# Gated cross-attention, top-2 expert routing, second cross-attention and fp8-scaled linear layer

A Trainium2 kernel in Tile, and a series of changes to it. Each change is traced through the code, then its result is given.

The kernel takes 2048 tokens in four groups of 512. `attend0` does the first cross-attention, picks two of twelve experts per token and scatters the normalised rows by expert into the DRAM tile `rows`. A loop over 39 blocks of 128 rows gathers them into four rotating `xb` buffers, runs two matmul layers with weights chosen by a register, and stores the results in `made`; picks of a null expert read the normalised row kept in the tail of `made`. `attend1` gathers both picks back into the residual `xs` and does the second attention, and a last loop applies a linear layer on values rounded to an fp8 grid. Dependencies between tile accesses supply the semaphores; only the TensorE order of the expert loop is fixed by hand.

## The inputs

The reference program's inputs, by name, type and shape:

~~~text
x: float32 [8, 256, 256]
ctx_512: float32 [8, 120, 128]
g_xattn: float32 [2]
g_ffn: float32 [2]
L0_xattn_Wq: float32 [256, 256]
L0_xattn_bq: float32 [256]
L0_xattn_Wk: float32 [128, 256]
L0_xattn_bk: float32 [256]
L0_xattn_Wv: float32 [128, 256]
L0_xattn_bv: float32 [256]
L0_ffn_gate_w: float32 [12, 256]
L0_ffn_expert_bias: float32 [12]
L0_ffn_w1: float32 [8, 512, 256]
L0_ffn_w2: float32 [8, 256, 512]
L1_xattn_Wq: float32 [256, 256]
L1_xattn_bq: float32 [256]
L1_xattn_Wk: float32 [128, 256]
L1_xattn_bk: float32 [256]
L1_xattn_Wv: float32 [128, 256]
L1_xattn_bv: float32 [256]
L1_xattn_Wo: float32 [256, 256]
L1_xattn_bo: float32 [256]
L1_ffn_weight: float32 [256, 256]
L1_ffn_bias: float32 [256]
~~~

## The kernel

This version passes the check below.

~~~python
import math
from contextlib import ExitStack
import concourse.bass as bass
import concourse.tile as tile
from concourse import bass_isa, mybir
from concourse.masks import make_identity
from concourse._compat import with_exitstack
F32 = mybir.dt.float32
BF16 = mybir.dt.bfloat16
I32 = mybir.dt.int32
AF = mybir.ActivationFunctionType
ALU = mybir.AluOpType
AX = mybir.AxisListType
P = 128
B, S, D = 8, 256, 256
SK, KD = 120, 128
DC = D // P
NT = 4
G = NT * P
NG = B * S // G
BG = G // S
TB = S // P
NE, NZ, DFF = 8, 4, 512
ET = NE + NZ
FC = DFF // P
H, DK = 16, 16
HC = P // DK
EPS = 1e-5
FP8_MAX = 448.0
T = B * S
ROOM = T
NB = (2 * T + NE * (P - 1)) // P
FAR = 1 << 15
@with_exitstack
def flamingo_gated(ctx: ExitStack, tc: tile.TileContext, a: dict, out: bass.AP):
    nc = tc.nc
    PSUM = bass.MemoryType.PSUM
    const = ctx.enter_context(tc.tile_pool(name="const", bufs=1))
    wts = ctx.enter_context(tc.tile_pool(name="wts", bufs=1))
    res = ctx.enter_context(tc.tile_pool(name="res", bufs=1))
    moe = ExitStack()
    wexp = moe.enter_context(tc.tile_pool(name="wexp", bufs=1, side="right"))
    work = ctx.enter_context(tc.tile_pool(name="work", bufs=2))
    small = ctx.enter_context(tc.tile_pool(name="small", bufs=3))
    first_ps = ExitStack()
    ps = first_ps.enter_context(tc.tile_pool(name="ps", bufs=1, space=PSUM))
    first = ExitStack()
    att0 = first.enter_context(tc.tile_pool(name="att0", bufs=2))
    dram = ctx.enter_context(tc.tile_pool(name="dram", bufs=1, space=bass.MemoryType.DRAM))
    rows = dram.tile([NE * ROOM, D], I32, name="rows")
    made = dram.tile([NB * P + T, D], F32, name="made")
    def big(name):
        return ps.tile([P, 2, 512], F32, tag="big", bufs=3, name=name)
    def one(name, shape=(P, 512), dtype=F32):
        return ps.tile(list(shape), dtype, tag="one", bufs=2, name=name)
    xs = []
    x_in = a["x"].rearrange("b s d -> (b s) d")
    for g in range(NG):
        xs.append(res.tile([P, NT, D], F32, name=f"x_{g}"))
    def load_x(g):
        nc.sync.dma_start(
            out=xs[g],
            in_=x_in[g * G : (g + 1) * G, :].rearrange("(c p) d -> p c d", p=P),
        )
    def load_rows(name, key, cols, pool=wts):
        n = a[key].shape[0] // P
        t = pool.tile([P, n, cols], F32, name=name, bufs=1)
        nc.sync.dma_start(out=t, in_=a[key].rearrange("(c p) e -> p c e", p=P))
        return t
    def load_col(name, key):
        t = const.tile([P, DC], F32, name=name)
        with nc.allow_non_contiguous_dma(reason="a bias of 256 words, once"):
            nc.gpsimd.dma_start(out=t, in_=a[key].rearrange("(c p) -> p c", p=P))
        return t
    def load_row(name, t, key):
        nc.gpsimd.dma_start(out=t, in_=a[key].partition_broadcast(t.shape[0]))
    load_x(0)
    ctxT = att0.tile([P, B * SK], F32, name="ctxT", bufs=1)
    nc.sync.dma_start(out=ctxT, in_=a["ctxT"])
    wk = att0.tile([P, 2, D], F32, name="wk", bufs=1)
    wv = att0.tile([P, 2, D], F32, name="wv", bufs=1)
    for i in range(2):
        nc.sync.dma_start(out=wk[:, i, :], in_=a[f"L{i}_xattn_Wk"])
        nc.sync.dma_start(out=wv[:, i, :], in_=a[f"L{i}_xattn_Wv"])
    wq0 = load_rows("wq0", "L0_xattn_Wq", D, att0)
    for g in range(1, NG):
        load_x(g)
    gate = load_rows("gate", "gate_wT", ET)
    w1 = wexp.tile([P, NE, DC * DFF], F32, name="w1")
    w2 = wexp.tile([P, NE, FC * D], F32, name="w2")
    for e in range(NE):
        nc.sync.dma_start(
            out=w1[:, e, :].rearrange("p (c f) -> p c f", c=DC),
            in_=a["w1T"][e].rearrange("(c p) f -> p c f", p=P),
        )
        nc.sync.dma_start(
            out=w2[:, e, :].rearrange("p (c d) -> p c d", c=FC),
            in_=a["w2T"][e].rearrange("(c p) d -> p c d", p=P),
        )
    wq1 = load_rows("wq1", "L1_xattn_Wq", D)
    wo1 = load_rows("wo1", "L1_xattn_Wo", D)
    wf = load_rows("wf", "ffn_wT", D)
    bq = [load_col(f"bq{i}", f"L{i}_xattn_bq") for i in range(2)]
    bk = [load_col(f"bk{i}", f"L{i}_xattn_bk") for i in range(2)]
    gt = const.tile([P, 4], F32, name="gt")
    load_row("gx", gt[:, 0:2], "g_xattn")
    load_row("gf", gt[:, 2:4], "g_ffn")
    bv = const.tile([SK, 2, D], F32, name="bv")
    for i in range(2):
        load_row("bv", bv[:, i, :], f"L{i}_xattn_bv")
    ebias = const.tile([P, ET], F32, name="ebias")
    load_row("ebias", ebias, "L0_ffn_expert_bias")
    bo = const.tile([P, D], F32, name="bo")
    load_row("bo", bo, "L1_xattn_bo")
    bf = const.tile([P, D], F32, name="bf")
    load_row("bf", bf, "L1_ffn_bias")
    ident = const.tile([P, P], F32, name="ident")
    make_identity(nc, ident)
    identb = const.tile([P, P], BF16, name="identb")
    nc.vector.tensor_copy(identb, ident)
    mhalf = const.tile([P, NT], F32, name="mhalf")
    nc.gpsimd.memset(mhalf, -0.5)
    hmask = const.tile([P, HC], F32, name="hmask")
    nc.gpsimd.memset(hmask, 1.0)
    nc.gpsimd.affine_select(
        out=hmask, in_=hmask, compare_op=ALU.is_ge, fill=0.0, base=0,
        pattern=[[-DK, HC]], channel_multiplier=1,
    )
    nc.gpsimd.affine_select(
        out=hmask, in_=hmask, compare_op=ALU.is_ge, fill=0.0, base=DK - 1,
        pattern=[[DK, HC]], channel_multiplier=-1,
    )
    place_i = const.tile([P, ET], I32, name="place_i")
    nc.gpsimd.iota(place_i, pattern=[[1, ET]], base=-ET, channel_multiplier=0)
    place = const.tile([P, ET], F32, name="place")
    nc.vector.tensor_copy(place, place_i)
    def counted(name, shape, *patterns):
        t = const.tile([P, *shape], F32, name=name)
        ti = const.tile([P, *shape], I32, name=f"{name}_i")
        for part, pattern, base, by in patterns:
            nc.gpsimd.iota(ti[..., part], pattern=pattern, base=base, channel_multiplier=by)
        nc.vector.tensor_copy(t, ti)
        return t
    where = counted(
        "where", (T // P, ET),
        (slice(0, NE), [[0, T // P], [ROOM, NE]], 0, 0),
        (slice(NE, ET), [[P, T // P], [0, NZ]], FAR + NB * P, 1),
    )
    room = counted("room", (NE,), (slice(0, NE), [[ROOM, NE]], 0, 0))
    block = counted("block", (NB,), (slice(0, NB), [[1, NB]], 0, 0))
    block_row = counted("block_row", (NB,), (slice(0, NB), [[P, NB]], 0, 1))
    before_f = const.tile([P, P], F32, name="before_f")
    nc.gpsimd.memset(before_f, 1.0)
    nc.gpsimd.affine_select(
        out=before_f, in_=before_f, compare_op=ALU.is_ge, fill=0.0, base=-1,
        pattern=[[1, P]], channel_multiplier=-1,
    )
    before = const.tile([P, P], BF16, name="before")
    nc.vector.tensor_copy(before, before_f)
    every = const.tile([P, P], BF16, name="every")
    nc.gpsimd.memset(every, 1.0)
    earlier = const.tile([P, NE, NE], F32, name="earlier")
    nc.gpsimd.memset(earlier, 1.0)
    nc.gpsimd.affine_select(
        out=earlier, in_=earlier, compare_op=ALU.is_ge, fill=0.0, base=-1,
        pattern=[[1, NE], [-1, NE]], channel_multiplier=0,
    )
    chosen = const.tile([P, T // P + 1, NE], BF16, name="chosen")
    nc.gpsimd.memset(chosen[:, 0, :], 0.0)
    tg = const.tile([P, 4], F32, name="tg")
    nc.scalar.activation(tg, gt, AF.Tanh)
    g_x = [tg[:, 0:1], tg[:, 1:2]]
    g_f = [tg[:, 2:3], tg[:, 3:4]]
    kT = [
        pool.tile([P, DC, B * SK], F32, name=f"kT{i}", bufs=1)
        for i, pool in enumerate((att0, res))
    ]
    KN = B * SK // 2
    for i in range(2):
        for ec in range(DC):
            pk = big(f"pk_{i}_{ec}")
            for n in range(2):
                nc.tensor.matmul(
                    pk[:, n, :KN], wk[:, i, ec * P : (ec + 1) * P],
                    ctxT[:, n * KN : (n + 1) * KN], start=True, stop=True,
                )
            nc.vector.tensor_scalar(
                kT[i][:, ec, :].rearrange("p (n k) -> p n k", n=2), pk[:, :, :KN],
                bk[i][:, ec : ec + 1], None, ALU.add,
            )
    v0 = att0.tile([SK, B, D], F32, name="v0", bufs=1)
    v1 = res.tile([SK, B, H, DK + 1], F32, name="v1")
    nc.gpsimd.memset(v1[:, :, :, DK : DK + 1], 1.0)
    for b in range(B):
        pv = one(f"pv_{b}")
        nc.tensor.matmul(
            pv[:SK, :], ctxT[:, b * SK : (b + 1) * SK], wv.rearrange("p i e -> p (i e)"),
            start=True, stop=True,
        )
        nc.vector.tensor_tensor(v0[:, b, :], pv[:SK, :D], bv[:, 0, :], ALU.add)
        nc.vector.tensor_tensor(
            v1[:, b, :, 0:DK], pv[:SK, D:].rearrange("p (h k) -> p h k", h=H),
            bv[:, 1, :].rearrange("p (h k) -> p h k", h=H), ALU.add,
        )
    def layernorm(x, dst, name):
        st = small.tile([P, NT, 6], F32, tag="ln_st", name=f"st_{name}")
        mv = small.tile([P, NT, 2], F32, tag="ln_mv", name=f"mv_{name}")
        for c in range(NT):
            nc.vector.bn_stats(st[:, c, :], x[:, c, :])
            nc.vector.bn_aggr(mv[:, c, :], st[:, c, :])
        ve = small.tile([P, NT], F32, tag="ln_ve", name=f"ve_{name}")
        nc.vector.tensor_scalar(ve, mv[:, :, 1], EPS, None, ALU.add)
        rstd = small.tile([P, NT], F32, tag="ln_rs", name=f"rs_{name}")
        nc.gpsimd.tensor_tensor(rstd, ve, mhalf, ALU.pow)
        for c in range(NT):
            nc.vector.tensor_scalar(
                dst[:, c, :], x[:, c, :], mv[:, c, 0:1], rstd[:, c : c + 1],
                ALU.subtract, ALU.mult,
            )
    def transposed(src, dst, name):
        pt = big(f"pt_{name}")
        for dc in range(DC):
            for c in range(NT):
                nc.tensor.transpose(
                    pt[:, dc, c * P : (c + 1) * P], src[:, c, dc * P : (dc + 1) * P], ident
                )
        nc.scalar.copy(dst, pt)
    def queries(w, b, xT, name):
        pq = big(f"pq_{name}")
        qT = work.tile([P, DC, G], F32, tag="qT", name=f"qT_{name}", bufs=4)
        for ec in range(DC):
            for dc in range(DC):
                nc.tensor.matmul(
                    pq[:, ec, :], w[:, dc, ec * P : (ec + 1) * P], xT[:, dc, :],
                    start=(dc == 0), stop=(dc == DC - 1),
                )
            nc.scalar.activation(
                qT[:, ec, :], pq[:, ec, :], AF.Identity, bias=b[:, ec : ec + 1]
            )
        return qT
    def fp8_scale(most, name):
        al = small.tile([P, 1], F32, tag="q_all", name=f"al_{name}")
        nc.gpsimd.partition_all_reduce(al, most, P, bass_isa.ReduceOp.max)
        s = const.tile([P, 1], F32, name=f"s_{name}")
        nc.vector.tensor_scalar(al, al, 1e-12, None, ALU.max)
        nc.vector.reciprocal(s, al)
        nc.vector.tensor_scalar(s, s, FP8_MAX, FP8_MAX, ALU.mult, ALU.min)
        inv = const.tile([P, 1], F32, name=f"inv_{name}")
        nc.vector.reciprocal(inv, s)
        return s, inv
    def quantised(pool, src, s, dst, n, name):
        y = pool.tile([P, n], F32, tag="q_y", name=f"qy_{name}")
        m = pool.tile([P, n], F32, tag="q_m", name=f"qm_{name}")
        nc.vector.tensor_scalar(y, src, s, FP8_MAX, ALU.mult, ALU.min)
        nc.vector.tensor_scalar(
            m.bitcast(I32), y.bitcast(I32), 0x7F800000, None, ALU.bitwise_and
        )
        nc.vector.tensor_scalar(m, m, 2.0**-6, 1.5 * 2.0**20, ALU.max, ALU.mult)
        nc.vector.scalar_tensor_tensor(y, y, -FP8_MAX, m, ALU.max, ALU.add)
        nc.vector.tensor_tensor(dst, y, m, ALU.subtract)
    wmax = small.tile([P, 1], F32, tag="wmax", name="wmax")
    nc.vector.tensor_reduce(wmax, wf, AX.XY, ALU.max, apply_absolute_value=True)
    s_w, inv_w = fp8_scale(wmax, "w")
    wqT = const.tile([P, DC, D], BF16, name="wqT")
    quantised(
        att0, wf.rearrange("p c e -> p (c e)"), s_w, wqT.rearrange("p c e -> p (c e)"), DC * D, "w"
    )
    picks, spots, shares = [], [], []
    def in_steps(parts):
        live, coming = [], list(parts)
        while live or coming:
            live = coming[:1] + live
            coming = coming[1:]
            live = [part for part in live if next(part, part) is not part]
    def attend0(g):
        x = xs[g]
        xn = work.tile([P, NT, D], F32, tag="xn", bufs=3, name=f"xn_{g}")
        layernorm(x, xn, f"a{g}")
        xT = work.tile([P, DC, G], F32, tag="xT", name=f"xT_{g}")
        transposed(xn, xT, f"a{g}")
        qT = queries(wq0, bq[0], xT, f"a{g}")
        sc = one(f"sc_{g}", (P, NT, SK))
        for c in range(NT):
            b = g * BG + c // TB
            for ec in range(DC):
                nc.tensor.matmul(
                    sc[:, c, :], qT[:, ec, c * P : (c + 1) * P],
                    kT[0][:, ec, b * SK : (b + 1) * SK],
                    start=(ec == 0), stop=(ec == DC - 1),
                )
        nmax = small.tile([P, NT], F32, tag="nmax", name=f"nmax_{g}")
        nc.vector.tensor_reduce(nmax, sc, AX.X, ALU.max, negate=True)
        es = att0.tile([P, NT, SK], F32, tag="es", name=f"es_{g}")
        ssum = small.tile([P, NT], F32, tag="ssum", name=f"ssum_{g}")
        for c in range(NT):
            nc.scalar.activation(
                es[:, c, :], sc[:, c, :], AF.Exp, bias=nmax[:, c : c + 1],
                accum_out=ssum[:, c : c + 1],
            )
        yield
        pe = one(f"pe_{g}", (SK, G))
        for c in range(NT):
            nc.tensor.transpose(pe[:, c * P : (c + 1) * P], es[:, c, :], ident)
        eT = att0.tile([SK, G], F32, tag="eT", name=f"eT_{g}")
        nc.vector.tensor_copy(eT, pe)
        po = big(f"po_{g}").rearrange("p n (c d) -> p (n c) d", d=D)
        for c in range(NT):
            nc.tensor.matmul(
                po[:, c, :], eT[:, c * P : (c + 1) * P], v0[:, g * BG + c // TB, :],
                start=True, stop=True,
            )
        rs = small.tile([P, NT], F32, tag="rs", name=f"rs_{g}")
        nc.vector.reciprocal(rs, ssum)
        nc.vector.tensor_scalar(rs, rs, g_x[0], None, ALU.mult)
        for c in range(NT):
            nc.vector.scalar_tensor_tensor(
                x[:, c, :], po[:, c, :], rs[:, c : c + 1], x[:, c, :], ALU.mult, ALU.add
            )
        xn = work.tile([P, NT, D], F32, tag="xn", bufs=3, name=f"xn2_{g}")
        layernorm(x, xn, f"b{g}")
        yield
        xT = work.tile([P, DC, G], F32, tag="xT", name=f"xnT2_{g}")
        transposed(xn, xT, f"b{g}")
        pl = one(f"pl_{g}", (P, NT, ET))
        for c in range(NT):
            for dc in range(DC):
                nc.tensor.matmul(
                    pl[:, c, :], xT[:, dc, c * P : (c + 1) * P], gate[:, dc, :],
                    start=(dc == 0), stop=(dc == DC - 1),
                )
        def t3(tag):
            return small.tile([P, NT, ET], F32, tag=tag, name=f"{tag}_{g}")
        def t2(tag):
            return small.tile([P, NT], F32, tag=tag, name=f"{tag}_{g}")
        def wide(t):
            return t.unsqueeze(2).to_broadcast([P, NT, ET])
        places = place.unsqueeze(1).to_broadcast([P, NT, ET])
        pick = res.tile([P, NT, 2, ET], F32, name=f"pick_{g}")
        def first_max(lg, n):
            m, at = t2(f"m{n}"), t2(f"at{n}")
            eq, oh = t3(f"eq{n}"), pick[:, :, n - 1, :]
            nc.vector.tensor_reduce(m, lg, AX.X, ALU.max)
            nc.vector.tensor_tensor(eq, lg, wide(m), ALU.is_equal)
            nc.vector.tensor_tensor(eq, eq, places, ALU.mult)
            nc.vector.tensor_reduce(at, eq, AX.X, ALU.min)
            nc.vector.tensor_tensor(oh, places, wide(at), ALU.is_equal)
            return m, oh
        lg = t3("lg")
        nc.vector.tensor_tensor(
            lg, pl, ebias.unsqueeze(1).to_broadcast([P, NT, ET]), ALU.add
        )
        m1, oh1 = first_max(lg, 1)
        lg2 = t3("lg2")
        nc.vector.scalar_tensor_tensor(lg2, oh1, -3.0e38, lg, ALU.mult, ALU.add)
        m2, oh2 = first_max(lg2, 2)
        share = res.tile([P, NT, 2], F32, name=f"share_{g}")
        ed, wa, wb = t2("ed"), share[:, :, 0], share[:, :, 1]
        nc.vector.tensor_tensor(ed, m2, m1, ALU.subtract)
        nc.scalar.activation(ed, ed, AF.Exp)
        nc.vector.tensor_scalar(wa, ed, 1.0, None, ALU.add)
        nc.vector.reciprocal(wa, wa)
        nc.vector.tensor_scalar(wa, wa, g_f[0], None, ALU.mult)
        nc.vector.tensor_tensor(wb, ed, wa, ALU.mult)
        both = small.tile([P, NT, NE], BF16, tag="both", name=f"both_{g}")
        nc.vector.tensor_tensor(both, oh1[:, :, :NE], oh2[:, :, :NE], ALU.add)
        for c in range(NT):
            i = g * NT + c
            nc.vector.tensor_tensor(chosen[:, i + 1, :], chosen[:, i, :], both[:, c, :], ALU.add)
        pr = one(f"pr_{g}", (P, NT, NE))
        nc.tensor.matmul(pr, before, both, start=True, stop=False)
        nc.tensor.matmul(pr, every, chosen[:, g * NT : (g + 1) * NT, :], start=False, stop=True)
        at = where[:, g * NT : (g + 1) * NT, :]
        nc.vector.tensor_tensor(at[:, :, :NE], at[:, :, :NE], pr, ALU.add)
        spot = res.tile([P, NT, 2], F32, name=f"spot_{g}")
        for k in range(2):
            mine = t3("mine")
            nc.vector.tensor_tensor(mine, pick[:, :, k, :], at, ALU.mult)
            nc.vector.tensor_reduce(spot[:, :, k], mine, AX.X, ALU.add)
        to = res.tile([P, NT, 2], I32, name=f"to_{g}")
        nc.vector.tensor_copy(to, spot)
        for c in range(NT):
            for k in range(2):
                ins = nc.gpsimd.indirect_dma_start(
                    out=rows, out_offset=bass.IndirectOffsetOnAxis(ap=to[:, c, k : k + 1], axis=0),
                    in_=xn[:, c, :].bitcast(I32), in_offset=None, bounds_check=NE * ROOM - 1, oob_is_err=False,
                ).ins
                tc.declare_no_dep(ins, group="rows", reason="each row is one pick's")
                tc.add_to_no_dep_group("rows", ins)
        first_row = NB * P + g * G
        nc.sync.dma_start(
            out=made[first_row : first_row + G, :].rearrange("(c p) d -> p c d", p=P), in_=xn
        )
        picks.append(pick)
        spots.append(spot)
        shares.append(share)
    in_steps([attend0(g) for g in range(NG)])
    first.close()
    ex = moe.enter_context(tc.tile_pool(name="ex", bufs=2, side="right"))
    def row_of(name, n=NE, dtype=F32):
        return const.tile([P, n], dtype, name=name)
    pc = one("pc", (P, NE))
    nc.tensor.matmul(pc, every, chosen[:, T // P, :], start=True, stop=True)
    count = row_of("count")
    nc.vector.tensor_copy(count, pc)
    filled_i = row_of("filled_i", dtype=I32)
    nc.vector.tensor_scalar(filled_i, count, float(P - 1), None, ALU.add)
    nc.vector.tensor_scalar(filled_i, filled_i, 7, None, ALU.arith_shift_right)
    filled = row_of("filled")
    nc.vector.tensor_copy(filled, filled_i)
    start = row_of("start")
    pairs = const.tile([P, NE, NE], F32, name="pairs")
    nc.vector.tensor_tensor(
        pairs, earlier, filled.unsqueeze(1).to_broadcast([P, NE, NE]), ALU.mult
    )
    nc.vector.tensor_reduce(start, pairs, AX.X, ALU.add)
    end = row_of("end")
    nc.vector.tensor_tensor(end, start, filled, ALU.add)
    ahead, reach = row_of("ahead"), row_of("reach")
    nc.vector.scalar_tensor_tensor(ahead, start, -float(P), room, ALU.mult, ALU.add)
    nc.vector.scalar_tensor_tensor(reach, start, float(P), count, ALU.mult, ALU.add)
    def of_blocks(name):
        return const.tile([P, NB, NE], F32, name=name)
    def experts(t):
        return t.unsqueeze(1).to_broadcast([P, NB, NE])
    block_e = block.unsqueeze(2).to_broadcast([P, NB, NE])
    past, its, tmp = of_blocks("past"), of_blocks("its"), of_blocks("tmp")
    nc.vector.tensor_tensor(past, block_e, experts(end), ALU.is_ge)
    which = row_of("which", NB)
    nc.vector.tensor_reduce(which, past, AX.X, ALU.add)
    which_i = row_of("which_i", NB, I32)
    nc.vector.tensor_scalar(which_i, which, float(NE - 1), None, ALU.min)
    nc.vector.tensor_tensor(its, block_e, experts(start), ALU.is_ge)
    nc.vector.tensor_tensor(its, its, past, ALU.subtract)
    source, until = row_of("source", NB), row_of("until", NB)
    nc.vector.tensor_tensor(tmp, its, experts(ahead), ALU.mult)
    nc.vector.tensor_reduce(source, tmp, AX.X, ALU.add)
    nc.vector.tensor_tensor(tmp, its, experts(reach), ALU.mult)
    nc.vector.tensor_reduce(until, tmp, AX.X, ALU.add)
    nc.vector.tensor_tensor(until, until, block_row, ALU.is_gt)
    nc.vector.tensor_tensor(source, source, block_row, ALU.add)
    nc.vector.tensor_scalar(source, source, float(FAR), None, ALU.add)
    from_i = row_of("from_i", NB, I32)
    nc.vector.scalar_tensor_tensor(from_i, until, -float(FAR), source, ALU.mult, ALU.add)
    shift = row_of("shift", ET)
    nc.vector.memset(shift[:, NE:], -float(FAR))
    nc.vector.scalar_tensor_tensor(shift[:, :NE], start, float(P), room, ALU.mult, ALU.subtract)
    backs = []
    for g in range(NG):
        moved = small.tile([P, NT, 2, ET], F32, tag="moved", name=f"moved_{g}")
        nc.vector.tensor_tensor(
            moved, picks[g], shift.unsqueeze(1).unsqueeze(1).to_broadcast([P, NT, 2, ET]), ALU.mult
        )
        by = small.tile([P, NT, 2], F32, tag="by", name=f"by_{g}")
        nc.vector.tensor_reduce(by, moved, AX.X, ALU.add)
        back_i = res.tile([P, NT, 2], I32, name=f"back_{g}")
        nc.vector.tensor_tensor(back_i, by, spots[g], ALU.add)
        backs.append(back_i)
    NX = 4
    xb = [ex.tile([P, D], F32, name=f"xb_{i}", bufs=1) for i in range(NX)]
    for t in xb:
        nc.vector.memset(t, 0.0)
    def fetch(j):
        nc.gpsimd.indirect_dma_start(
            out=xb[j % NX].bitcast(I32), out_offset=None, in_=rows,
            in_offset=bass.IndirectOffsetOnAxis(ap=from_i[:, j : j + 1], axis=0),
            bounds_check=NE * ROOM - 1, oob_is_err=False,
        )
    def bank(name, tag, shape=(P, 512)):
        return pe_.tile(list(shape), F32, tag=tag, name=name)
    first_ps.close()
    pe_ = moe.enter_context(tc.tile_pool(name="moe_ps", bufs=2, space=PSUM))
    xbT, hid, hidT = {}, {}, {}
    def turn_x(j):
        pt = bank(f"bx_{j}", "bx", (P, DC, P))
        for dc in range(DC):
            nc.tensor.transpose(pt[:, dc, :], xb[j % NX][:, dc * P : (dc + 1) * P], ident)
        xbT[j] = ex.tile([P, DC, P], F32, tag="xbT", name=f"xbT_{j}")
        nc.vector.tensor_copy(xbT[j], pt)
    def hidden(j):
        e = nc.tensor.value_load(which_i[0:1, j : j + 1], min_val=0, max_val=NE - 1)
        ph = bank(f"bh_{j}", "bh", (P, DFF))
        for dc in range(DC):
            nc.tensor.matmul(
                ph, xbT[j][:, dc, :],
                w1[:, bass.ds(e, 1), dc * DFF : (dc + 1) * DFF].rearrange("p o f -> p (o f)"),
                start=(dc == 0), stop=(dc == DC - 1),
            )
        hid[j] = ex.tile([P, DFF], F32, tag="hid", name=f"hid_{j}")
        nc.scalar.activation(hid[j], ph, AF.Silu)
        return e
    def turn_h(j):
        pt = bank(f"bt_{j}", "bt", (P, FC, P))
        for f in range(FC):
            nc.tensor.transpose(pt[:, f, :], hid[j][:, f * P : (f + 1) * P], ident)
        hidT[j] = ex.tile([P, FC, P], F32, tag="hidT", name=f"hidT_{j}")
        nc.vector.tensor_copy(hidT[j], pt)
    def result(j, e):
        py = bank(f"by_{j}", "by", (P, D))
        for f in range(FC):
            nc.tensor.matmul(
                py, hidT[j][:, f, :],
                w2[:, bass.ds(e, 1), f * D : (f + 1) * D].rearrange("p o d -> p (o d)"),
                start=(f == 0), stop=(f == FC - 1),
            )
        yb = ex.tile([P, D], F32, tag="yb", name=f"yb_{j}", bufs=3)
        nc.scalar.copy(yb, py)
        nc.sync.dma_start(out=made[j * P : (j + 1) * P, :], in_=yb)
    regs = {}
    with tc.manual_schedule(engines={mybir.EngineType.PE}):
        for j in range(NX):
            fetch(j)
        turn_x(0)
        for j in range(NB + 1):
            if j >= 1:
                turn_h(j - 1)
            if j < NB:
                regs[j] = hidden(j)
            if j + 1 < NB:
                turn_x(j + 1)
            if j + NX < NB:
                fetch(j + NX)
            if j >= 1:
                result(j - 1, regs[j - 1])
    moe.close()
    ps = ctx.enter_context(tc.tile_pool(name="ps", bufs=1, space=PSUM))
    late = ctx.enter_context(tc.tile_pool(name="late", bufs=1))
    second = ExitStack()
    att1 = second.enter_context(tc.tile_pool(name="att1", bufs=2))
    amax = const.tile([P, NG], F32, name="amax")
    xn4 = []
    def attend1(g):
        x = xs[g]
        for c in range(NT):
            for k in range(2):
                y = att1.tile([P, D], F32, tag="y", name=f"y_{g}_{c}_{k}", bufs=8)
                nc.gpsimd.indirect_dma_start(
                    out=y, out_offset=None, in_=made,
                    in_offset=bass.IndirectOffsetOnAxis(ap=backs[g][:, c, k : k + 1], axis=0),
                    bounds_check=NB * P + T - 1, oob_is_err=False,
                )
                nc.vector.scalar_tensor_tensor(
                    x[:, c, :], y, shares[g][:, c, k : k + 1], x[:, c, :], ALU.mult, ALU.add
                )
        xn = work.tile([P, NT, D], F32, tag="xn", bufs=3, name=f"xn3_{g}")
        layernorm(x, xn, f"c{g}")
        xT = work.tile([P, DC, G], F32, tag="xT", name=f"xT3_{g}")
        transposed(xn, xT, f"c{g}")
        qT = queries(wq1, bq[1], xT, f"c{g}")
        kbd = {}
        for b in range(g * BG, (g + 1) * BG):
            t = att1.tile([P, DC, HC, SK], F32, tag="kbd", name=f"kbd_{b}", bufs=4)
            for ec in range(DC):
                nc.gpsimd.tensor_tensor(
                    t[:, ec, :, :],
                    kT[1][:, ec, b * SK : (b + 1) * SK].unsqueeze(1).to_broadcast([P, HC, SK]),
                    hmask.unsqueeze(2).to_broadcast([P, HC, SK]), ALU.mult,
                )
            kbd[b] = t
        cat = att1.tile([P, NT, D], F32, tag="cat", name=f"cat_{g}")
        def weights(c, ec):
            b = g * BG + c // TB
            sc = big(f"s3_{g}_{c}_{ec}")
            keys = kbd[b][:, ec, :, :].rearrange("p (n h) k -> p n (h k)", n=2)
            for n in range(2):
                nc.tensor.matmul(
                    sc[:, n, : HC // 2 * SK], qT[:, ec, c * P : (c + 1) * P], keys[:, n, :],
                    start=True, stop=True,
                )
            sv = sc[:, :, : HC // 2 * SK].rearrange("p n (h k) -> p n h k", k=SK)
            mx = small.tile([P, 2, HC // 2], F32, tag="mx", name=f"mx_{g}_{c}_{ec}")
            nc.vector.tensor_reduce(mx, sv, AX.X, ALU.max)
            es = att1.tile([P, HC, SK], F32, tag="es3", name=f"es3_{g}_{c}_{ec}")
            nc.vector.tensor_tensor(
                es.rearrange("p (n h) k -> p n h k", n=2), sv,
                mx.unsqueeze(3).to_broadcast([P, 2, HC // 2, SK]), ALU.subtract,
            )
            nc.scalar.activation(es, es, AF.Exp, scale=1.0 / math.sqrt(DK))
            return c, ec, es
        def turned(c, ec, es):
            pe = big(f"pe3_{g}_{c}_{ec}").rearrange("p n (h t) -> p (n h) t", t=P)
            for h in range(HC):
                nc.tensor.transpose(pe[:SK, h, :], es[:, h, :], ident)
            eT = att1.tile([SK, HC, P], F32, tag="eT3", name=f"eT3_{g}_{c}_{ec}")
            nc.scalar.copy(eT, pe[:SK])
            return c, ec, eT
        def values(c, ec, eT):
            b = g * BG + c // TB
            pa = one(f"pa_{g}_{c}_{ec}", (P, HC, DK + 1))
            for h in range(HC):
                nc.tensor.matmul(
                    pa[:, h, :], eT[:, h, :], v1[:, b, ec * HC + h, :], start=True, stop=True
                )
            rd = small.tile([P, HC], F32, tag="rd", name=f"rd_{g}_{c}_{ec}")
            nc.vector.reciprocal(rd, pa[:, :, DK])
            nc.vector.tensor_tensor(
                cat[:, c, ec * P : (ec + 1) * P].rearrange("p (h k) -> p h k", h=HC),
                pa[:, :, 0:DK], rd.unsqueeze(2).to_broadcast([P, HC, DK]), ALU.mult,
            )
        yield
        units = [(c, ec) for c in range(NT) for ec in range(DC)]
        weighed, across = [], []
        for n in range(len(units) + 2):
            if n < len(units):
                weighed.append(weights(*units[n]))
            if across:
                values(*across.pop(0))
            if 1 <= n <= len(units):
                across.append(turned(*weighed.pop(0)))
            yield
        cT = work.tile([P, DC, G], F32, tag="xT", name=f"cT_{g}")
        transposed(cat, cT, f"d{g}")
        po = big(f"po3_{g}").rearrange("p n (c d) -> p (n c) d", d=D)
        for c in range(NT):
            for dc in range(DC):
                nc.tensor.matmul(
                    po[:, c, :], cT[:, dc, c * P : (c + 1) * P], wo1[:, dc, :],
                    start=(dc == 0), stop=(dc == DC - 1),
                )
        nc.vector.tensor_tensor(
            cat, po, bo.unsqueeze(1).to_broadcast([P, NT, D]), ALU.add
        )
        nc.vector.scalar_tensor_tensor(x, cat, g_x[1], x, ALU.mult, ALU.add)
        xn4.append(late.tile([P, NT, D], F32, name=f"xn4_{g}"))
        layernorm(x, xn4[g], f"d{g}")
        nc.vector.tensor_reduce(
            amax[:, g : g + 1], xn4[g], AX.XY, ALU.max, apply_absolute_value=True
        )
    parts = [attend1(g) for g in range(NG)]
    next(parts[0])
    for g in range(NG):
        for n in range(6):
            next(parts[g])
        if g + 1 < NG:
            next(parts[g + 1])
        for _ in parts[g]:
            pass
    second.close()
    ffn = ctx.enter_context(tc.tile_pool(name="ffn", bufs=2))
    xmax = small.tile([P, 1], F32, tag="xmax", name="xmax")
    nc.vector.tensor_reduce(xmax, amax, AX.X, ALU.max)
    s_x, inv_x = fp8_scale(xmax, "x")
    back = const.tile([P, 1], F32, name="back")
    nc.vector.tensor_tensor(back, inv_x, inv_w, ALU.mult)
    out_rows = out.rearrange("b s d -> (b s) d")
    for g in range(NG):
        xq = ffn.tile([P, NT, D], BF16, tag="xq", name=f"xq_{g}")
        quantised(
            ffn, xn4[g].rearrange("p c d -> p (c d)"), s_x, xq.rearrange("p c d -> p (c d)"),
            NT * D, f"x{g}",
        )
        pt = one(f"pt4_{g}", (P, DC, G), BF16)
        for dc in range(DC):
            for c in range(NT):
                nc.tensor.transpose(
                    pt[:, dc, c * P : (c + 1) * P], xq[:, c, dc * P : (dc + 1) * P], identb
                )
        xqT = ffn.tile([P, DC, G], BF16, tag="xqT", name=f"xqT_{g}")
        nc.scalar.copy(xqT, pt)
        pf = big(f"pf_{g}").rearrange("p n (c d) -> p (n c) d", d=D)
        for c in range(NT):
            for dc in range(DC):
                nc.tensor.matmul(
                    pf[:, c, :], xqT[:, dc, c * P : (c + 1) * P], wqT[:, dc, :],
                    start=(dc == 0), stop=(dc == DC - 1),
                )
        yb = ffn.tile([P, NT, D], BF16, tag="yb", name=f"yb_{g}")
        nc.vector.scalar_tensor_tensor(
            yb, pf, back, bf.unsqueeze(1).to_broadcast([P, NT, D]), ALU.mult, ALU.add
        )
        ot = work.tile([P, NT, D], F32, tag="xn", bufs=3, name=f"ot_{g}")
        nc.vector.scalar_tensor_tensor(ot, yb, g_f[1], xs[g], ALU.mult, ALU.add)
        nc.sync.dma_start(
            out=out_rows[g * G : (g + 1) * G, :].rearrange("(c p) d -> p c d", p=P), in_=ot
        )
_SAME = [
    "x", "g_xattn", "g_ffn",
    "L0_xattn_Wq", "L0_xattn_bq", "L0_xattn_Wk", "L0_xattn_bk", "L0_xattn_Wv", "L0_xattn_bv",
    "L0_ffn_expert_bias",
    "L1_xattn_Wq", "L1_xattn_bq", "L1_xattn_Wk", "L1_xattn_bk", "L1_xattn_Wv", "L1_xattn_bv",
    "L1_xattn_Wo", "L1_xattn_bo", "L1_ffn_bias",
]
def kernel(**inputs):
    import numpy as np
    import concourse.bacc as bacc
    from concourse.bass_utils import run_bass_kernel_spmd as run
    given = {n: np.asarray(v) for n, v in inputs.items()}
    arrays = {n: given[n] for n in _SAME}
    arrays["ctxT"] = given["ctx_512"].reshape(B * SK, KD).T
    arrays["gate_wT"] = given["L0_ffn_gate_w"].T
    arrays["w1T"] = given["L0_ffn_w1"].transpose(0, 2, 1)
    arrays["w2T"] = given["L0_ffn_w2"].transpose(0, 2, 1)
    arrays["ffn_wT"] = given["L1_ffn_weight"].T
    arrays = {f"in_{n}": np.ascontiguousarray(v) for n, v in arrays.items()}
    nc = bacc.Bacc("TRN2", target_bir_lowering=False, num_devices=1)
    aps = {
        n[3:]: nc.dram_tensor(n, v.shape, mybir.dt.from_np(v.dtype), kind="ExternalInput").ap()
        for n, v in arrays.items()
    }
    out = nc.dram_tensor("out", (B, S, D), F32, kind="ExternalOutput").ap()
    with tile.TileContext(nc) as tc:
        flamingo_gated(tc, aps, out)
    r = run(nc, [arrays], core_ids=[0])
    return r.results[0]["out"]
~~~

## The check

Each version is built for the chip and then run in the instruction-level simulator with its race detector on. The run must end, and the outputs must be finite and agree with the reference within bounds. A version can fail by a data race (a PSUM bank conflict among them), a semaphore race, a deadlock, NaN or inf, wrong values, a read of memory that it has not written, or a refusal by the build. The simulator fills memory that was never written with NaN and refuses most reads of bytes that still belong to an earlier tile. Tile gives a tile its slot at its first write; tiles of one tag take their slots in the order in which the code first writes them, while other ready work may be reordered; a deadlock over slots is found when the kernel is built.

## Change 1, to the kernel above

~~~diff
--- before.py
+++ after.py
@@ -38,8 +38,6 @@
     const = ctx.enter_context(tc.tile_pool(name="const", bufs=1))
     wts = ctx.enter_context(tc.tile_pool(name="wts", bufs=1))
     res = ctx.enter_context(tc.tile_pool(name="res", bufs=1))
-    moe = ExitStack()
-    wexp = moe.enter_context(tc.tile_pool(name="wexp", bufs=1, side="right"))
     work = ctx.enter_context(tc.tile_pool(name="work", bufs=2))
     small = ctx.enter_context(tc.tile_pool(name="small", bufs=3))
     first_ps = ExitStack()
@@ -47,7 +45,7 @@
     first = ExitStack()
     att0 = first.enter_context(tc.tile_pool(name="att0", bufs=2))
     dram = ctx.enter_context(tc.tile_pool(name="dram", bufs=1, space=bass.MemoryType.DRAM))
-    rows = dram.tile([NE * ROOM, D], I32, name="rows")
+    rows = dram.tile([NE * ROOM, D], F32, name="rows")
     made = dram.tile([NB * P + T, D], F32, name="made")
     def big(name):
         return ps.tile([P, 2, 512], F32, tag="big", bufs=3, name=name)
@@ -86,8 +84,8 @@
     for g in range(1, NG):
         load_x(g)
     gate = load_rows("gate", "gate_wT", ET)
-    w1 = wexp.tile([P, NE, DC * DFF], F32, name="w1")
-    w2 = wexp.tile([P, NE, FC * D], F32, name="w2")
+    w1 = wts.tile([P, NE, DC * DFF], F32, name="w1")
+    w2 = wts.tile([P, NE, FC * D], F32, name="w2")
     for e in range(NE):
         nc.sync.dma_start(
             out=w1[:, e, :].rearrange("p (c f) -> p c f", c=DC),
@@ -382,7 +380,7 @@
             for k in range(2):
                 ins = nc.gpsimd.indirect_dma_start(
                     out=rows, out_offset=bass.IndirectOffsetOnAxis(ap=to[:, c, k : k + 1], axis=0),
-                    in_=xn[:, c, :].bitcast(I32), in_offset=None, bounds_check=NE * ROOM - 1, oob_is_err=False,
+                    in_=xn[:, c, :], in_offset=None, bounds_check=NE * ROOM - 1, oob_is_err=False,
                 ).ins
                 tc.declare_no_dep(ins, group="rows", reason="each row is one pick's")
                 tc.add_to_no_dep_group("rows", ins)
@@ -395,7 +393,8 @@
         shares.append(share)
     in_steps([attend0(g) for g in range(NG)])
     first.close()
-    ex = moe.enter_context(tc.tile_pool(name="ex", bufs=2, side="right"))
+    moe = ExitStack()
+    ex = moe.enter_context(tc.tile_pool(name="ex", bufs=2))
     def row_of(name, n=NE, dtype=F32):
         return const.tile([P, n], dtype, name=name)
     pc = one("pc", (P, NE))
@@ -461,7 +460,7 @@
         nc.vector.memset(t, 0.0)
     def fetch(j):
         nc.gpsimd.indirect_dma_start(
-            out=xb[j % NX].bitcast(I32), out_offset=None, in_=rows,
+            out=xb[j % NX], out_offset=None, in_=rows,
             in_offset=bass.IndirectOffsetOnAxis(ap=from_i[:, j : j + 1], axis=0),
             bounds_check=NE * ROOM - 1, oob_is_err=False,
         )
@@ -517,6 +516,8 @@
                 regs[j] = hidden(j)
             if j + 1 < NB:
                 turn_x(j + 1)
+                if j + 1 + NX - 1 < NB and j + NX >= NX:
+                    pass
             if j + NX < NB:
                 fetch(j + NX)
             if j >= 1:
~~~

The change moves `w1` and `w2` from the right-side pool `wexp` into `wts`, opens `ex` on the default side after `first.close()`, and makes `rows` and both indirect transfers on it F32. Two things are to be checked: whether the pools open together during `attend1` and the final loop fit in SBUF with both weights resident, and whether `rows` has one dtype at its scatter and in `fetch`.

With `w1` and `w2` in `wts`, 8 × 1024 words each, 64 KiB per partition stays allocated to the end, because `moe.close()` no longer frees them. When `att1` opens, the live pools are `wts` at about 70 KiB, `work` at 36 (four `qT`, three `xn`, two `xT` of 4 KiB), `res` at 34, `late` at 16, `const` at about 15 and `small` at about 6. That is about 177 KiB of the roughly 208 usable that the Trainium skill's page "SBUF — State Buffer" gives, leaving about 31.

`att1` needs eight `y` of 1 KiB, four `kbd` of 7.5, two `cat` of 4, two `es3` of 3.75 and two `eT3` of 4: 8 + 30 + 8 + 7.5 + 8 = 61.5 KiB. The `ffn` pool of the final loop needs only 28.

`rows`, `xn[:, c, :]` and `xb[j % NX]` are all F32, so the scatter and `fetch` agree. The build refuses the pool `att1`, which does not fit.

Verdict: the build refuses it.

Result: the version was refused by the build.

~~~text
ValueError: Not enough space for pool "att1" with 61.5 kb per partition, max_allocated=0 in MemoryType.SB. There was 30.6875 kb per partition left
  Pool allocated at kernel.py:529
  line 702, in kernel: flamingo_gated(tc, aps, out)
~~~

## Change 2, to the kernel above

~~~diff
--- before.py
+++ after.py
@@ -30,6 +30,7 @@
 T = B * S
 ROOM = T
 NB = (2 * T + NE * (P - 1)) // P
+NU0 = (2 * T * NE // ET + NE * P * 3 // 4) // P + 1
 FAR = 1 << 15
 @with_exitstack
 def flamingo_gated(ctx: ExitStack, tc: tile.TileContext, a: dict, out: bass.AP):
@@ -48,7 +49,7 @@
     att0 = first.enter_context(tc.tile_pool(name="att0", bufs=2))
     dram = ctx.enter_context(tc.tile_pool(name="dram", bufs=1, space=bass.MemoryType.DRAM))
     rows = dram.tile([NE * ROOM, D], I32, name="rows")
-    made = dram.tile([NB * P + T, D], F32, name="made")
+    made = dram.tile([NB * P + T, D], I32, name="made")
     def big(name):
         return ps.tile([P, 2, 512], F32, tag="big", bufs=3, name=name)
     def one(name, shape=(P, 512), dtype=F32):
@@ -388,7 +389,7 @@
                 tc.add_to_no_dep_group("rows", ins)
         first_row = NB * P + g * G
         nc.sync.dma_start(
-            out=made[first_row : first_row + G, :].rearrange("(c p) d -> p c d", p=P), in_=xn
+            out=made[first_row : first_row + G, :].rearrange("(c p) d -> p c d", p=P), in_=xn.bitcast(I32)
         )
         picks.append(pick)
         spots.append(spot)
@@ -415,6 +416,8 @@
     nc.vector.tensor_reduce(start, pairs, AX.X, ALU.add)
     end = row_of("end")
     nc.vector.tensor_tensor(end, start, filled, ALU.add)
+    blocks_i = row_of("blocks_i", 1, I32)
+    nc.vector.tensor_copy(blocks_i, end[:, NE - 1 : NE])
     ahead, reach = row_of("ahead"), row_of("reach")
     nc.vector.scalar_tensor_tensor(ahead, start, -float(P), room, ALU.mult, ALU.add)
     nc.vector.scalar_tensor_tensor(reach, start, float(P), count, ALU.mult, ALU.add)
@@ -504,23 +507,28 @@
             )
         yb = ex.tile([P, D], F32, tag="yb", name=f"yb_{j}", bufs=3)
         nc.scalar.copy(yb, py)
-        nc.sync.dma_start(out=made[j * P : (j + 1) * P, :], in_=yb)
-    regs = {}
-    with tc.manual_schedule(engines={mybir.EngineType.PE}):
-        for j in range(NX):
-            fetch(j)
-        turn_x(0)
-        for j in range(NB + 1):
-            if j >= 1:
-                turn_h(j - 1)
-            if j < NB:
-                regs[j] = hidden(j)
-            if j + 1 < NB:
-                turn_x(j + 1)
-            if j + NX < NB:
-                fetch(j + NX)
-            if j >= 1:
-                result(j - 1, regs[j - 1])
+        nc.sync.dma_start(out=made[j * P : (j + 1) * P, :], in_=yb.bitcast(I32))
+    def blocks(first, last):
+        regs = {}
+        with tc.manual_schedule(engines={mybir.EngineType.PE}):
+            for j in range(first, min(first + NX, last)):
+                fetch(j)
+            turn_x(first)
+            for j in range(first, last + 1):
+                if j > first:
+                    turn_h(j - 1)
+                if j < last:
+                    regs[j] = hidden(j)
+                if j + 1 < last:
+                    turn_x(j + 1)
+                if j + NX < last:
+                    fetch(j + NX)
+                if j > first:
+                    result(j - 1, regs[j - 1])
+    blocks(0, NU0)
+    filled_blocks = nc.values_load(blocks_i[0:1, 0:1], min_val=0, max_val=NB)
+    with tc.If(filled_blocks > NU0):
+        blocks(NU0, NB)
     moe.close()
     ps = ctx.enter_context(tc.tile_pool(name="ps", bufs=1, space=PSUM))
     late = ctx.enter_context(tc.tile_pool(name="late", bufs=1))
@@ -534,7 +542,7 @@
             for k in range(2):
                 y = att1.tile([P, D], F32, tag="y", name=f"y_{g}_{c}_{k}", bufs=8)
                 nc.gpsimd.indirect_dma_start(
-                    out=y, out_offset=None, in_=made,
+                    out=y.bitcast(I32), out_offset=None, in_=made,
                     in_offset=bass.IndirectOffsetOnAxis(ap=backs[g][:, c, k : k + 1], axis=0),
                     bounds_check=NB * P + T - 1, oob_is_err=False,
                 )
~~~

The change declares `made` as I32 with bitcasts at its accesses, and runs expert blocks from `NU0` onward only under `tc.If(filled_blocks > NU0)`. Two things are to be checked: whether every row of `made` that `backs` addresses is written when the conditional is skipped, and whether tiles and registers used by `blocks(NU0, NB)` are allocated, ordered and released correctly around the conditional.

An expert pick's entry in `backs` is 128·`start[e]` plus a rank below `count[e]`, so its row lies below 128·`end[NE - 1]`, and `blocks_i` holds `end[NE - 1]`. `NU0` is (2730 + 768) // 128 + 1 = 28. With `filled_blocks` at most 28, every such row is below 3584, and `blocks(0, NU0)` writes rows 0 to 3583. Otherwise the branch writes blocks 28 to 38. Null picks address row 4992 + token, written in `attend0`. Every access to `made` pairs I32 with I32, so the bits of `y` are unchanged floats.

`blocks(NU0, NB)` starts afresh with fetches 28 to 31 and `turn_x(28)`. Its `regs`, `xbT`, `hid`, `hidT`, `yb` and PSUM tiles are filled and consumed inside the branch. The first call ends with `turn_h(27)` and `result(27)`, so no half-used tile crosses over. The branch is scheduled as one unit: `fetch(28)` follows `turn_x(24)`, the last reader of that `xb`, and the gathers of `attend1` follow the branch. Both paths leave every addressed row written.

Verdict: it passes the check.

Result: the version passed the check.

## Change 3, to the kernel above

~~~diff
--- before.py
+++ after.py
@@ -47,7 +47,7 @@
     first = ExitStack()
     att0 = first.enter_context(tc.tile_pool(name="att0", bufs=2))
     dram = ctx.enter_context(tc.tile_pool(name="dram", bufs=1, space=bass.MemoryType.DRAM))
-    rows = dram.tile([NE * ROOM, D], I32, name="rows")
+    rows = dram.tile([NE * ROOM, D], F32, name="rows")
     made = dram.tile([NB * P + T, D], F32, name="made")
     def big(name):
         return ps.tile([P, 2, 512], F32, tag="big", bufs=3, name=name)
@@ -517,6 +517,8 @@
                 regs[j] = hidden(j)
             if j + 1 < NB:
                 turn_x(j + 1)
+                if j + 1 + NX - 1 < NB and j + NX >= NX:
+                    pass
             if j + NX < NB:
                 fetch(j + NX)
             if j >= 1:
@@ -548,7 +550,7 @@
         qT = queries(wq1, bq[1], xT, f"c{g}")
         kbd = {}
         for b in range(g * BG, (g + 1) * BG):
-            t = att1.tile([P, DC, HC, SK], F32, tag="kbd", name=f"kbd_{b}", bufs=4)
+            t = att1.tile([P, DC, HC, SK], F32, tag="kbd", name=f"kbd_{b}")
             for ec in range(DC):
                 nc.gpsimd.tensor_tensor(
                     t[:, ec, :, :],
~~~

The change declares `rows` as F32, leaves the I32 bitcasts at its scatter and in `fetch`, adds an empty branch, and drops `kbd` from four buffers to the pool's two. Two things are to be checked: whether float values survive the trip through `rows` to `xb`, and whether each `kbd` slot can be released to the next group without a deadlock or an overwritten unread tile.

The scatter goes from an I32 view of `xn` into F32 `rows`, and `fetch` from `rows` into an I32 view of `xb`. The Trainium skill's page "DMA: Bandwidth & Descriptors" treats differing dtypes as a cast, allowed on GpSimd, which issues both. So each bit pattern is converted as an integer to fp32 and back. Its magnitude is at most 2^31, where fp32 steps are at most 128, and the way back is exact. The pattern moves by less than 128 of a binade's 2^23 counts: under 2^-16 relative, finer than the kernel's own BF16 `yb`.

Each group writes two `kbd` tiles; units 0 to 3 read the first, units 4 to 7 the second. Six `next(parts[g])` trace units 0 to 5, then `next(parts[g + 1])` writes two more. The first takes a slot whose reads are all traced. The second waits for units 6 and 7. Those wait for nothing that touches group g + 1's `kbd`: their `big` tiles queue behind its `transposed` and `queries`, which come before its `kbd` and do not read it, and its own units follow all of `parts[g]`. The wait ends.

Verdict: it passes the check.

Result: the version passed the check.

## Change 4, to the kernel above

~~~diff
--- before.py
+++ after.py
@@ -30,6 +30,7 @@
 T = B * S
 ROOM = T
 NB = (2 * T + NE * (P - 1)) // P
+NU0 = (2 * T * NE // ET + NE * P * 3 // 4) // P + 1
 FAR = 1 << 15
 @with_exitstack
 def flamingo_gated(ctx: ExitStack, tc: tile.TileContext, a: dict, out: bass.AP):
@@ -388,7 +389,7 @@
                 tc.add_to_no_dep_group("rows", ins)
         first_row = NB * P + g * G
         nc.sync.dma_start(
-            out=made[first_row : first_row + G, :].rearrange("(c p) d -> p c d", p=P), in_=xn
+            out=made[first_row : first_row + G, :].rearrange("(c p) d -> p c d", p=P), in_=xn.bitcast(I32)
         )
         picks.append(pick)
         spots.append(spot)
@@ -415,6 +416,8 @@
     nc.vector.tensor_reduce(start, pairs, AX.X, ALU.add)
     end = row_of("end")
     nc.vector.tensor_tensor(end, start, filled, ALU.add)
+    blocks_i = row_of("blocks_i", 1, I32)
+    nc.vector.tensor_copy(blocks_i, end[:, NE - 1 : NE])
     ahead, reach = row_of("ahead"), row_of("reach")
     nc.vector.scalar_tensor_tensor(ahead, start, -float(P), room, ALU.mult, ALU.add)
     nc.vector.scalar_tensor_tensor(reach, start, float(P), count, ALU.mult, ALU.add)
@@ -534,7 +537,7 @@
             for k in range(2):
                 y = att1.tile([P, D], F32, tag="y", name=f"y_{g}_{c}_{k}", bufs=8)
                 nc.gpsimd.indirect_dma_start(
-                    out=y, out_offset=None, in_=made,
+                    out=y.bitcast(I32), out_offset=None, in_=made,
                     in_offset=bass.IndirectOffsetOnAxis(ap=backs[g][:, c, k : k + 1], axis=0),
                     bounds_check=NB * P + T - 1, oob_is_err=False,
                 )
~~~

The change adds `NU0` and `blocks_i`, and bitcasts to I32 the `xn` source written to `made` and the `y` destination gathered from it, while `made` stays F32. Two things are to be checked: whether the sync-queue write from `xn.bitcast(I32)` into `made` is a transfer its queue allows, and whether the gather into `y.bitcast(I32)` delivers the float values that the later multiply-add reads.

`made` is declared F32. In `attend0` the source of the write into its tail is now `xn.bitcast(I32)`, and the call that issues it is `nc.sync.dma_start`. An int32 source and a float32 destination differ in dtype, so this transfer is a cast, although both elements are 4 bytes wide. The Trainium skill's page "DMA: Bandwidth & Descriptors" ties a casting DMA to the software descriptors of GpSimd and says that this is enforced at build time; the sync queue uses the hardware generator. The call is reached in the last segment of `attend0(0)`, and the build refuses it there.

The gather is issued by `nc.gpsimd`, where a cast is legal. It would store the integer value of each float of `made` in `y`, and the multiply-add would read those integer bits as F32, so the floats would not be delivered. That is a second fault, but `attend1` is traced only after every `attend0`, so the sync write is met first.

Verdict: the build refuses it.

Result: the version was refused by the build.

~~~text
ValueError: only gpsimd can initiate dmas that cast (dtypes that differ, or float32r to float32r), but attempted to cast in_=AP(tensor=Tile(name='xn2_0_395', shape=VecI64([128, 4, 256]), dtype=dt.int32, base_partition=0, manual_sbuf_range=None, manual_base_name=None, donated_from=None), offset=0, ap=[[1024, 128], [256, 4], [1, 256]], const_val=None, runtime_checks=(), dep_tracking_offset=None) to out=AP(tensor=Tile(name='made_82', shape=VecI64([7040, 256]), dtype=dt.float32, base_partition=0, manual_sbuf_range=None, manual_base_name=None, donated_from=None), offset=1277952, ap=[[256, 128], [32768, 4], [1, 256]], const_val=None, runtime_checks=(), dep_tracking_offset=None)
  line 704, in kernel: flamingo_gated(tc, aps, out)
  line 397, in flamingo_gated: in_steps([attend0(g) for g in range(NG)])
[cut]
~~~

## Change 5, on top of change 3

~~~diff
--- before.py
+++ after.py
@@ -382,7 +382,7 @@
             for k in range(2):
                 ins = nc.gpsimd.indirect_dma_start(
                     out=rows, out_offset=bass.IndirectOffsetOnAxis(ap=to[:, c, k : k + 1], axis=0),
-                    in_=xn[:, c, :].bitcast(I32), in_offset=None, bounds_check=NE * ROOM - 1, oob_is_err=False,
+                    in_=xn[:, c, :], in_offset=None, bounds_check=NE * ROOM - 1, oob_is_err=False,
                 ).ins
                 tc.declare_no_dep(ins, group="rows", reason="each row is one pick's")
                 tc.add_to_no_dep_group("rows", ins)
@@ -461,7 +461,7 @@
         nc.vector.memset(t, 0.0)
     def fetch(j):
         nc.gpsimd.indirect_dma_start(
-            out=xb[j % NX].bitcast(I32), out_offset=None, in_=rows,
+            out=xb[j % NX], out_offset=None, in_=rows,
             in_offset=bass.IndirectOffsetOnAxis(ap=from_i[:, j : j + 1], axis=0),
             bounds_check=NE * ROOM - 1, oob_is_err=False,
         )
@@ -517,8 +517,6 @@
                 regs[j] = hidden(j)
             if j + 1 < NB:
                 turn_x(j + 1)
-                if j + 1 + NX - 1 < NB and j + NX >= NX:
-                    pass
             if j + NX < NB:
                 fetch(j + NX)
             if j >= 1:
~~~

The change removes the I32 bitcasts from the scatter into `rows` and from `fetch`, where `rows` is F32, and deletes the empty branch. Two things are to be checked: whether `xn`, `rows` and `xb` agree in dtype at both indirect transfers, and whether each `fetch` into `xb[j % NX]` stays ordered against the memset and the `turn_x` reads of that buffer.

`xn` comes from `work` as F32, `rows` is F32 in the version it starts from, and the four `xb` tiles are F32. The scatter moves 256 words from `xn[:, c, :]` into a row of `rows`, and `fetch` moves 256 words of a row into `xb[j % NX]`. Source and destination agree at both transfers, so each 1 KiB row is copied bit for bit.

`nc.vector.memset(t, 0.0)` on the four buffers is traced before the opening `fetch(0)` to `fetch(3)`, a tracked write after write. A row whose index is at least `FAR` = 32768 exceeds the bound 16383 and keeps zeros or an earlier block's finite row. In iteration j, `fetch(j + NX)` refills buffer j % 4. Its reader `turn_x(j)` was traced in iteration j - 1, or before the loop for j = 0, so the gather waits for those transposes. `turn_x(j + 4)` is traced in iteration j + 3 and waits for the gather; the last pair is `fetch(38)` in iteration 34 and `turn_x(38)` in iteration 37.

Verdict: it passes the check.

Result: the version passed the check.

## Change 6, to the kernel above

~~~diff
--- before.py
+++ after.py
@@ -461,7 +461,7 @@
         nc.vector.memset(t, 0.0)
     def fetch(j):
         nc.gpsimd.indirect_dma_start(
-            out=xb[j % NX].bitcast(I32), out_offset=None, in_=rows,
+            out=xb[j % NX], out_offset=None, in_=rows,
             in_offset=bass.IndirectOffsetOnAxis(ap=from_i[:, j : j + 1], axis=0),
             bounds_check=NE * ROOM - 1, oob_is_err=False,
         )
~~~

The change drops the I32 bitcast from the destination of `fetch`, so `xb` is gathered as F32 from `rows`, which stays I32 and is scattered from bitcast `xn`. Two things are to be checked: whether the gather delivers to `xb` the float values that were scattered, and whether rows skipped by `bounds_check` leave finite values in `xb`.

`rows` is I32 and is scattered from `xn[:, c, :].bitcast(I32)`, so each word holds the bit pattern of a layer-normalised float. `fetch` now reads int32 words and writes the F32 tile `xb[j % NX]`. GpSimd may issue a transfer whose dtypes differ, so the build accepts it, and the transfer casts. The value 1.0, pattern 0x3F800000, arrives as 1065353216.0; -1.0, pattern 0xBF800000, arrives as -1082130432.0. The floats that were scattered do not reach `xb`.

A skipped row has an index of at least 32768 against the bound 16383. It keeps the memset's 0.0 or an earlier block's row, and cast integers have magnitude at most 2^31, so every word of `xb` stays finite.

`turn_x`, `hidden` and `result` carry inputs of order 10^9 through `w1` and `w2` into `made`, and `attend1` adds them, times `shares`, to `x`. `layernorm` writes its result elsewhere and leaves `x` as it is, so the size stays in the residual, and the last loop adds `xs[g]` into `ot`. The output is wrong by many orders of magnitude.

Verdict: it gives wrong values.

Result: the version gave wrong values.

~~~text
output 0 (8, 256, 256): relative error 3.173e+08 (under 2e-2 is asked for); farthest at (0, 1, 189): 2448238848.0 for 0.17659606039524078
~~~

## Change 7, to the kernel above

~~~diff
--- before.py
+++ after.py
@@ -534,7 +534,7 @@
             for k in range(2):
                 y = att1.tile([P, D], F32, tag="y", name=f"y_{g}_{c}_{k}", bufs=8)
                 nc.gpsimd.indirect_dma_start(
-                    out=y, out_offset=None, in_=made,
+                    out=y.bitcast(I32), out_offset=None, in_=made,
                     in_offset=bass.IndirectOffsetOnAxis(ap=backs[g][:, c, k : k + 1], axis=0),
                     bounds_check=NB * P + T - 1, oob_is_err=False,
                 )
~~~

The change bitcasts the gather destination `y` in `attend1` to I32, while the source `made` stays F32 and the following multiply-add reads `y` as F32. Two things are to be checked: whether `y` holds the float values of the addressed `made` rows after the gather, and whether the write through the bitcast view is ordered before the read of `y`.

`made` is F32 and both of its writers store floats: `xn` in `attend0` and `yb` in `result`. The gather reads float32 and writes int32 into `y.bitcast(I32)`. It is issued by `nc.gpsimd`, which may cast, so the build accepts it and each float is stored as an integer value. `nc.vector.scalar_tensor_tensor` then reads the same four bytes as F32. An element of -1.0 becomes the integer -1, pattern 0xFFFFFFFF: exponent all ones, mantissa not zero, a NaN. Every integer from -1 down to -8388607 has such a pattern, while 2.0 becomes 0x00000002, next to zero. Null picks gather layer-normalised rows of mean 0 and variance 1, where elements below -1 are ordinary.

The view is the same tile `y`, so the multiply-add waits for the gather's completion, and `bufs=8` holds the NT × 2 = 8 tiles of a group. The order holds. What is read in that order holds a NaN for each element that became such an integer, and it enters `x`.

Verdict: it produces NaN or inf.

Result: the version produced NaN or inf.

~~~text
NonfiniteError: y_0_0_0_2552 has 7690 nan elements, 23.468017578125%
~~~
